# Layer-normed multi-head cross-attention with output projection, GELU and residual

A Trainium2 kernel in raw Bass, and a series of changes to it. Each change is traced through the code, then its result is given.

The kernel handles one batch in four steps, each for a unit of four heads, and overlaps neighbouring units: in step t PE forms the "st" scores of unit t, the "s" scores of unit t + 1 and the query and key projections of unit t + 2. Projected queries and keys are split into high and low parts, which DMAs stack on rows 0 to 95 of `q_stack` and `k_stack`, two slots each. The "s" scores give row maxima; "mx" writes these as shift rows 96 to 127 of `q_stack`, so that the "st" matmul subtracts them before ACT's exponential. Semaphores counted per unit order the engines and DMAs: `q_stacked` and `k_stacked` tell PE that the copies have landed, and `stack_used` tells SP that a slot has been read. ACT, DVE, Pool and PE share the remaining work of normalisation, softmax sums, output projection, GELU and residual.

## The inputs

The reference program's inputs, by name, type and shape:

~~~text
x: float32 [32, 512, 512]
ctx_1024: float32 [32, 512, 512]
L0_xattn_q_norm_g: float32 [512]
L0_xattn_q_norm_b: float32 [512]
L0_xattn_kv_norm_g: float32 [512]
L0_xattn_kv_norm_b: float32 [512]
L0_xattn_Wq: float32 [512, 512]
L0_xattn_Wk: float32 [512, 512]
L0_xattn_Wv: float32 [512, 512]
L0_xattn_Wo: float32 [512, 512]
L0_xattn_bo: float32 [512]
~~~

## The kernel

This version passes the check below. Parts that the changes do not touch are left out, as marked.

~~~python
from contextlib import ExitStack
import concourse.bass as bass
from concourse import mybir
ALU = mybir.AluOpType
ACT = mybir.ActivationFunctionType
AX_X = mybir.AxisListType.X
AX_XY = mybir.AxisListType.XY
F32 = mybir.dt.float32
F32R = mybir.dt.float32r
P = 128
D = 512
NC = D // P
HEADS = 16
DH = D // HEADS
NZ = D // DH
HU = P // DH
NU = HEADS // HU
KROWS = 3 * DH
SROW = KROWS
SHIFTS = P - SROW
SCALE = float(DH) ** -0.5
EPS = 1e-5
TERMS = ((0, 0), (0, 1), (1, 0))
PARTS = 6
CHUNKS = len(TERMS) * NC // PARTS
NGEN = 3
NSCORE = 4
OVER_BATCH = ("v", "o", "gelu", "res_add", "store", "res", "load", "ln", "la", "lv", "norm", "x", "first_res", "ob")
ORDER = {
# ... lines 30 to 86 left out
PLAN_OF_ALL = {engine: items(engine) for engine in ORDER}
PLAN = PLAN_OF_ALL
def head_rank(item):
    return 0 if item[0] in ("load", "ln", "la", "lv", "norm", "x") else 2 if item[0] == "k" else 1
def head_rank_of_scores(item):
    return 0 if item[0] in ("q", "k") else 1
PLAN_OF_HEAD = {engine: [sorted(step, key=head_rank) if s == 2 else sorted(step, key=head_rank_of_scores) if s == 3 else step
                         for s, step in enumerate(steps)]
                for engine, steps in PLAN_OF_ALL.items()}
def plan_of(b):
    return PLAN_OF_HEAD if isinstance(b, int) and b == -1 else PLAN_OF_ALL
def first_of(plan, engine, s):
    return next(kind for kind, n, part in plan[engine][s] if kind in ("q", "k"))
# ... lines 100 to 106 left out
AFTER_ST = []
for _s in range(NU):
    _last = PLAN["pe"][_s].index(("st", NC - 1, HU - 1))
    AFTER_ST.append(next(_n for _kind, _n, _part in PLAN["pe"][_s][_last:] if _kind == "pv"))
SCORES = [[(_kind, HU * _n + _part) for _kind, _n, _part in PLAN["pe"][_s] if _kind in ("st", "s")] for _s in range(NU)]
SCORE_AT = {(_s, *_item): _i for _s in range(NU) for _i, _item in enumerate(SCORES[_s])}
PER_STEP = 2 * NC * HU
GEN = []
GEN_AT = {}
for _s in range(NU):
    for _kind, _n, _part in PLAN["pe"][_s]:
        if _part == 0 and _kind in ("v", "o", "x"):
            GEN_AT[(_kind, _n)] = len(GEN)
            GEN.append((_kind, {"v": _s // (NU - 1), "o": -1, "x": 1}[_kind], _n, 2 * NC if _kind == "x" else NC))
        if _part == 0 and _kind in ("q", "k", "m", "z"):
            _off = _s + {"q": 2, "k": 2, "m": 1, "z": -1}[_kind]
            GEN_AT[(_kind, _off % NU)] = len(GEN)
            GEN.append((_kind, _off // NU, _off % NU, NU))
def bank_before(i, count, banks):
    batch, at = divmod(i, count)
    return i - banks if at >= banks else batch * count - 1 - (count - 1 - at) % banks
def build(nc, x, ctx_in, q_g, q_b, kv_g, kv_b, wq, wk, wv, wo, bo, out):
    B = x.shape[0]
    with ExitStack() as es:
        def sb(name, shape, dt=F32):
            return es.enter_context(nc.sbuf_tensor(name, shape, dt))
        def ps(name):
            return es.enter_context(nc.psum_tensor(name, [P, D], F32))
        def sem(name):
            return es.enter_context(nc.semaphore(name))
        w_hl = {n: sb(f"w_{n}", [P, 2, NC, D], F32R) for n in "qkvo"}
        q_stack = sb("q_stack", [P, 2, HU, D], F32R)
        k_stack = sb("k_stack", [P, 2, HU, D], F32R)
        q_nat = sb("q_nat", [P, 2, D], F32R)
        k_nat = sb("k_nat", [P, 2, D], F32R)
        xt = {"x": sb("xT", [P, 2, NC, D], F32R), "c": sb("cT", [P, 2, NC, D], F32R)}
        v_sb = sb("v_sb", [P, NC, D])
        probs = sb("probs", [P, NC, HU, D])
        ctx_hl = sb("ctx_hl", [P, 2, NU, D], F32R)
        ctx_n = sb("ctx_n", [P, D])
        tok = sb("tok", [P, 2 * NC, D])
        res = sb("res", [P, 2, D])
        act_out = sb("act_out", [P, D])
        bias_all = sb("bias_all", [P, D])
        z_inv = sb("z_inv", [P, NZ])
# ... lines 152 to 158 left out
        chunk_mask = sb("chunk_mask", [P, NC])
        head_mask = sb("head_mask", [P, HU])
        stats = sb("stats", [P, 8, 6])
        moments = sb("moments", [P, 8, 2])
# ... lines 163 to 173 left out
        score = [ps(f"score{i}") for i in range(NSCORE)]
        ctx_ps = ps("ctx")
        gen = [ps(f"gen{i}") for i in range(NGEN)]
        full = {k: sem(f"{k}_in_psum") for k in "vomzxqk"}
        free = {k: sem(f"{k}_out_of_psum") for k in "vomzxqk"}
        st_full = sem("st_full")
        s_full = sem("s_full")
        exp_done = sem("exp_done")
        max_done = sem("max_done")
        pv_done = sem("pv_done")
        q_hi = sem("q_hi")
        k_hi = sem("k_hi")
        x_hi = sem("x_hi")
        max_cut_done = sem("max_cut_done")
        max_copied = sem("max_copied")
        shift_rows = sem("shift_rows")
        mask_made = sem("mask_made")
        stack_used = sem("stack_used")
        q_stacked = sem("q_stacked")
        k_stacked = sem("k_stacked")
        pool_added = sem("pool_added")
        ctx_read = sem("ctx_read")
        ctx_hi = sem("ctx_hi")
        ctx_split = sem("ctx_split")
        res_loaded = [sem(f"res_loaded{i}") for i in range(2)]
        act_out_free = sem("act_out_free")
        stored = [sem(f"stored{i}") for i in range(2)]
        tile_loaded = [sem(f"tile_loaded{i}") for i in range(8)]
        ln_stats = sem("ln_stats")
        ln_aggr = sem("ln_aggr")
        ln_var = sem("ln_var")
        ln_rstd = sem("ln_rstd")
        ln_done = sem("ln_done")
        ln_shift = sem("ln_shift")
        z_inverted = sem("z_inverted")
        z_spread = sem("z_spread")
        consts = sem("consts")
# ... lines 211 to 229 left out
        out_v = out.rearrange("b (i p) d -> (b i) p d", p=P)
        def known(b):
            return isinstance(b, int)
        def raw(ap):
            return ap.bitcast(F32)
        def valid(b):
            return not known(b) or 0 <= b < B
        def wait(eng, s, value):
            assert known(value) or value.min_val > 0
            if not known(value) or value > 0:
                eng.wait_ge(s, value)
        def last(b):
            return known(b) and b == B - 1
        def last_bank(n):
            if n < 2:
                return gen[(GEN_AT[("z", NU - 1)] + 1 + n) % NGEN]
            return score[n]
        def o_bank(b, n):
            return last_bank(n) if last(b) else gen_at("o", n)
        def unit(b, s, off):
            return b + (s + off) // NU, (s + off) % NU
        def gen_at(kind, n):
            return gen[GEN_AT[(kind, n)] % NGEN]
        def gen_bank(eng, b, kind, n):
            back = bank_before(GEN_AT[(kind, n)], len(GEN), NGEN)
            while back > -3 * len(GEN):
                kind2, off, n2, per = GEN[back % len(GEN)]
                b2 = b + off + back // len(GEN)
                if valid(b2):
                    wait(eng, free[kind2], b2 * per + n2 + 1)
                    break
                back = bank_before(back, len(GEN), NGEN)
            return gen_at(kind, n)
        def score_at(s, kind, i):
            return score[(PER_STEP * s + SCORE_AT[(s, kind, i)]) % NSCORE]
        def score_bank(eng, b, s, kind, i):
            back = bank_before(PER_STEP * s + SCORE_AT[(s, kind, i)], PER_STEP * NU, NSCORE)
            while back > -2 * PER_STEP * NU:
                b2, s2 = b + back // (PER_STEP * NU), back % (PER_STEP * NU) // PER_STEP
                kind2, i2 = SCORES[s2][back % PER_STEP]
                b3, u3 = unit(b2, s2, 0 if kind2 == "st" else 1)
                if valid(b3):
                    wait(eng, exp_done if kind2 == "st" else max_done, 16 * (NU * b3 + u3) + i2 + 1)
                    break
                back = bank_before(back, PER_STEP * NU, NSCORE)
            return score_at(s, kind, i)
        def restack(eng, u, nat, stack, parts, done):
            for third, part in parts:
                eng.dma_start(raw(stack[DH * third:DH * (third + 1), u % 2, :, :]),
                              raw(nat[:, part, :])).then_inc(done, 16)
        def by_head(name, ap):
            return ap.rearrange("p (u j d) -> p u j d", j=HU, d=DH) if name in "qk" else ap
        def scaled(name, c):
            return v_sb[:, c, :] if name == "q" else tok[:, c, :]
        def by_dim(name, ap):
            return ap.rearrange("p (u d j) -> p u j d", j=HU, d=DH) if name in "qk" else ap
        def all_batches(eng, batch):
            batch(-1)
            batch(0)
            with eng.Fori(1, B - 1) as b:
                batch(b)
            batch(B - 1)
            batch(B)
        block = es.enter_context(nc.Block())
        @block.sync
        def _(sp):
            def prepare(b, s):
                if (b, s) == (-1, 1):
                    for n, (name, w) in enumerate((("q", wq), ("k", wk), ("v", wv), ("o", wo))):
                        sp.dma_start(probs[:, n], w.rearrange("(c p) n -> p c n", p=P)).then_inc(w_loaded[name], 16)
            def load_tile(b, i):
                if valid(b - 1):
                    wait(sp, full["x"], 8 * (b - 1) + i + 1)
                src = x_v[NC * b + i] if i < NC else c_v[NC * b + i - NC]
                sp.dma_start(tok[:, i, :], src).then_inc(tile_loaded[i], 16)
            def load_residual(b, i):
                if last(b):
                    wait(sp, full["x"], 8 * (B - 1) + i + 1)
                    sp.dma_start(tok[:, i, :], x_v[NC * b + i]).then_inc(tile_loaded[i], 16)
                    return
                wait(sp, stored[i % 2], 16 * (2 * b + i // 2))
                sp.dma_start(res[:, i % 2, :], x_v[NC * b + i]).then_inc(res_loaded[i % 2], 16)
            def batch(b):
                PLAN = plan_of(b)
                for s in range(NU):
                    if known(b):
                        prepare(b, s)
                    b1, u1 = unit(b, s, 1)
                    b2, u2 = unit(b, s, 2)
                    for kind, n, part in PLAN["sp"][s]:
                        if kind == "load" and valid(b + 1):
                            load_tile(b + 1, n)
                        if kind in ("rq", "rk") and valid(b2) and not (kind == "rq" and known(b) and (b, s) == (-1, 2)):
                            which = kind[1]
                            wait(sp, free[which], NU * b2 + u2 + 1)
                            wait(sp, stack_used, NU * b2 + u2 + 1)
                            if which == "q":
                                restack(sp, u2, q_nat, q_stack, ((0, 0), (1, 0), (2, 1)), q_stacked)
                            else:
                                restack(sp, u2, k_nat, k_stack, ((0, 0), (1, 1), (2, 0)), k_stacked)
                        if kind == "res" and valid(b - 1) and not last(b - 1):
                            load_residual(b - 1, 2 + n)
                        if kind == "first_res" and valid(b):
                            load_residual(b, n)
                            if last(b):
                                load_residual(b, n + 2)
                        if kind == "store" and valid(b - 1):
                            wait(sp, act_out_free, 4 * (b - 1) + n + 2)
                            src = tok[:, n, :] if last(b - 1) else res[:, n % 2, :]
                            sp.dma_start(out_v[NC * (b - 1) + n], src).then_inc(stored[n % 2], 16)
            all_batches(sp, batch)
            for i in range(2):
                sp.wait_ge(stored[i], 16 * 2 * B)
        @block.gpsimd
        def _(pool):
            pool.memset(ident[:], 0.0).then_inc(consts, 1)
            pool.memset(ones[:], 1.0).then_inc(consts, 1)
            pool.memset(minus_half[:], -0.5).then_inc(consts, 1)
            pool.memset(low_row[:], 0.0).then_inc(consts, 1)
            pool.memset(cut_sign[:], 1.0).then_inc(consts, 1)
            pool.memset(act_out[:], 0.0).then_inc(act_out_free, 1)
            pool.wait_ge(consts, 5)
            pool.affine_select(out=ident[:], in_=ident[:], compare_op=ALU.not_equal, fill=1.0, base=0,
                               pattern=[[-1, P]], channel_multiplier=1).then_inc(consts, 1)
            pool.wait_ge(consts, 6)
            pool.affine_select(out=cut_sign[:], in_=cut_sign[:], compare_op=ALU.is_ge, fill=-1.0,
                               base=SROW + SHIFTS // 2 - 1, pattern=[[0, 1]], channel_multiplier=-1).then_inc(consts, 1)
            pool.wait_ge(consts, 7)
            pool.affine_select(out=low_row[:], in_=low_row[:], compare_op=ALU.is_ge, fill=1.0,
                               base=SROW + SHIFTS // 2 - 1, pattern=[[0, 1]], channel_multiplier=-1).then_inc(consts, 1)
            def prepare(b, s):
                if (b, s) == (-1, 2):
                    pool.wait_ge(cols_ready, 1)
                    pool.wait_ge(w_loaded["q"], 16)
                    for c in range(NC):
                        pool.tensor_scalar(by_dim("q", scaled("q", c)), by_head("q", probs[:, 0, c, :]),
                                           norm_cols[:, 0, c:c + 1], None, ALU.mult).then_inc(q_scaled, 1)
                    pool.wait_ge(w_loaded["k"], 16)
                    pool.wait_ge(full["x"], NC)
                    for c in range(3, NC):
                        pool.tensor_scalar(by_dim("k", scaled("k", c)), by_head("k", probs[:, 1, c, :]),
                                           norm_cols[:, 2, c:c + 1], None, ALU.mult).then_inc(k_scaled_pool, 1)
            def add(t, n):
                c, half = n // 2, n % 2
                heads = slice(HU // 2 * half, HU // 2 * (half + 1))
                wait(pool, exp_done, 16 * t + HU * (c + 1) + 2 * (half + 1))
                wait(pool, pv_done, 4 * t + c + 2)
                if c > 0:
                    wait(pool, pool_added, 6 * t + n - 1)
                pool.tensor_tensor(probs[:, c + 1, heads], probs[:, c + 1, heads], probs[:, c, heads],
                                   ALU.add).then_inc(pool_added, 1)
            def batch(b):
                PLAN = plan_of(b)
                for s in range(NU):
                    if known(b):
                        prepare(b, s)
                    bp, up = unit(b, s, -1)
                    for kind, n, part in PLAN["pool"][s]:
# ... lines 388 to 398 left out
                        if kind == "res_add" and valid(b - 1) and not last(b - 1):
                            wait(pool, free["o"], 4 * (b - 1) + n + 1)
                            wait(pool, res_loaded[n % 2], 16 * (2 * (b - 1) + n // 2 + 1))
                            pool.tensor_tensor(res[:, n % 2], res[:, n % 2], act_out[:], ALU.add).then_inc(act_out_free, 1)
                        if kind == "split" and valid(bp):
                            wait(pool, ctx_hi, NU * bp + up + 1)
# ... lines 405 to 408 left out
        def _(act):
# ... lines 410 to 427 left out
            def prepare(b, s):
                if (b, s) == (-1, 2):
                    high_weights(0, "q", 0)
                    act.wait_ge(cols_ready, 1)
                    act.wait_ge(w_loaded["k"], 16)
                    act.wait_ge(full["x"], NC)
                    for c in range(3):
                        act.activation(by_dim("k", scaled("k", c)), by_head("k", probs[:, 1, c, :]), ACT.Identity,
                                       scale=norm_cols[:, 2, c:c + 1]).then_inc(k_scaled, 1)
                    high_weights(1, "k", 2)
                    act.wait_ge(bias_cols, 1)
                    act.wait_ge(mask_made, 2)
                if (b, s) == (-1, 3):
                    high_weights(2, "v", 2)
                    high_weights(3, "o", None)
            def batch(b):
                PLAN = plan_of(b)
                for s in range(NU):
                    t = NU * b + s
                    b1, u1 = unit(b, s, 1)
                    b2, u2 = unit(b, s, 2)
                    bp, up = unit(b, s, -1)
                    for kind, n, part in PLAN["act"][s]:
                        if kind in ("q", "k") and known(b) and kind == first_of(PLAN, "act", s):
                            prepare(b, s)
                        if kind == "st" and valid(b):
                            if n < 3 and part % 2 == 0:
                                wait(act, pool_added, 6 * (t - 1) + 2 * n + part // 2 + 1)
                            if n == 3 and part == 0:
                                wait(act, full["z"], t)
                            i = HU * n + part
                            wait(act, st_full, 16 * t + i + 1)
                            act.activation(probs[:, n, part, :], score_at(s, "st", i)[:], ACT.Exp,
# ... lines 461 to 471 left out
                        if kind == "gelu" and valid(b - 1):
                            wait(act, o_biased, 4 * (b - 1) + n + 1)
                            if not last(b - 1):
                                wait(act, act_out_free, 4 * (b - 1) + n + 1)
                            dst = v_sb[:, n, :] if last(b - 1) else act_out[:]
                            act.activation(dst, o_bank(b - 1, n)[:], ACT.Gelu).then_inc(free["o"], 1)
                        if kind == "norm" and valid(b + 1):
                            tile = tok[:, n, :]
                            wait(act, ln_shift, 8 * (b + 1) + n + 1)
                            act.activation(tile, tile, ACT.Identity, bias=neg_shift[:, n:n + 1],
                                           scale=rstd[:, n:n + 1]).then_inc(ln_done, 1)
                        if kind == "x" and valid(b + 1):
                            wait(act, full["x"], 8 * (b + 1) + n + 1)
                            act.activation(xt["x" if n < NC else "c"][:, 0, :, P * (n % NC):P * (n % NC + 1)],
                                           gen_at("x", n)[:].rearrange("p (c n) -> p c n", c=NC),
                                           ACT.Identity).then_inc(x_hi, 1)
                        if kind == "q" and valid(b2):
                            wait(act, full["q"], NU * b2 + u2 + 1)
                            wait(act, q_stacked, 48 * (NU * b2 + u2))
                            act.activation(q_nat[:, 0, :], gen_at("q", u2)[:], ACT.Identity,
                                           bias=bias_q[:, u2:u2 + 1]).then_inc(q_hi, 1)
                            if known(b) and (b, s) == (-1, 2):
                                act.wait_ge(q_hi, 1)
                                act.wait_ge(stack_used, 1)
                                restack(act, u2, q_nat, q_stack, ((0, 0), (1, 0)), q_stacked)
                                act.wait_ge(free["q"], 1)
                                act.dma_start(raw(q_stack[2 * DH:3 * DH, u2 % 2, :, :]),
                                              raw(q_nat[:, 1, :])).then_inc(q_stacked, 16)
                        if kind == "k" and valid(b2):
                            wait(act, full["k"], NU * b2 + u2 + 1)
                            wait(act, k_stacked, 48 * (NU * b2 + u2))
                            if known(b) and (b, s) == (-1, 2):
                                act.wait_ge(bias_cols, 2)
                            act.activation(k_nat[:, 0, :], gen_at("k", u2)[:], ACT.Identity,
                                           bias=bias_k[:, u2:u2 + 1]).then_inc(k_hi, 1)
                        if kind == "mh" and valid(b1):
                            wait(act, full["m"], NU * b1 + u1 + 1)
                            wait(act, free["m"], NU * b1 + u1)
                            act.activation(max_cut[SROW:P, :], gen_at("m", u1)[SROW:P, 0:P], ACT.Identity,
                                           scale=cut_sign[SROW:P, 0:1]).then_inc(max_cut_done, 1)
                        if kind == "mx" and valid(b1):
                            wait(act, free["m"], NU * b1 + u1 + 1)
                            act.activation(q_stack[SROW:P, u1 % 2, :, P * n:P * (n + 1)],
                                           raw(max_hl[SROW:P, :]).unsqueeze(1).to_broadcast([SHIFTS, HU, P]),
                                           ACT.Identity, scale=chunk_mask[SROW:P, n:n + 1]).then_inc(shift_rows, 1)
            all_batches(act, batch)
        @block.vector
        def _(dve):
            dve.memset(maxes[:], 0.0)
            dve.memset(z_inv[:], 1.0).then_inc(stack_used, 2)
            dve.wait_ge(consts, 8)
            dve.tensor_reduce(chunk_mask[:], ident[:].rearrange("p (g c) -> p c g", c=NC), AX_X,
                              ALU.add).then_inc(mask_made, 1)
            dve.tensor_reduce(head_mask[:], ident[:].rearrange("p (g h c) -> p h g c", h=HU, c=NC), AX_XY,
                              ALU.add).then_inc(mask_made, 1)
            dve.wait_ge(cols_mm, 1)
            dve.tensor_copy(norm_cols[:], score[3][:, 0:4 * NC].rearrange("p (n c) -> p n c", c=NC)).then_inc(cols_ready, 1)
            def low_weights(n, name, gain):
                for c in range(NC):
                    dve.wait_ge(w_hi, NC * n + c + 1)
                    dst, high = w_hl[name][:, 1, c, :], raw(w_hl[name][:, 0, c, :])
                    if name in "qk":
                        dve.tensor_tensor(dst, scaled(name, c), high, ALU.subtract).then_inc(w_ready, 1)
                    elif gain is None:
                        dve.tensor_tensor(dst, probs[:, n, c, :], high, ALU.subtract).then_inc(w_ready, 1)
                    else:
                        dve.scalar_tensor_tensor(out=dst, in0=probs[:, n, c, :], scalar=norm_cols[:, gain, c:c + 1], in1=high,
                                                 op0=ALU.mult, op1=ALU.subtract).then_inc(w_ready, 1)
            def bias_row_out(n):
                dve.wait_ge(bias_mm, n + 1)
                dve.tensor_copy(res[0:1, n, :].rearrange("p (u d j) -> p u j d", j=HU, d=DH),
                                score[n][0:1, :].rearrange("p (u j d) -> p u j d", j=HU, d=DH)).then_inc(bias_row, 1)
            def heads_of_stack(slot):
                dve.tensor_copy(k_stack[SROW:P, slot, :, :],
                                head_mask[SROW:P, :].unsqueeze(2).to_broadcast([SHIFTS, HU, D])).then_inc(mask_made, 1)
            def bias_column_out(n, dst):
                dve.wait_ge(bias_turned, n + 1)
                dve.tensor_copy(dst[:], score[2 + n][:, 0:NU]).then_inc(bias_cols, 1)
            def prepare(b, s):
                if (b, s) == (-1, 2):
                    bias_row_out(0)
                    low_weights(0, "q", 0)
                    bias_column_out(0, bias_q)
                    bias_row_out(1)
                    dve.wait_ge(mask_made, 2)
                    heads_of_stack(0)
                    low_weights(1, "k", 2)
                    bias_column_out(1, bias_k)
                    heads_of_stack(1)
                    dve.wait_ge(bias_cols, 2)
                if (b, s) == (-1, 3):
                    dve.wait_ge(bias_mm, 3)
                    dve.tensor_copy(bias_v[:], score[3][:, 0:NU]).then_inc(bias_cols, 1)
                    low_weights(2, "v", 2)
                    low_weights(3, "o", None)
                if (b, s) == (0, 0):
                    dve.wait_ge(bo_mm, 1)
                    dve.tensor_copy(bias_all[:], ctx_ps[:]).then_inc(bo_ready, 1)
                    dve.wait_ge(bo_ready, 1)
            def low_part(dst, psum, hi, done, bias=None):
                if bias is None:
                    dve.tensor_tensor(dst, psum, raw(hi), ALU.subtract).then_inc(done, 1)
                else:
                    dve.scalar_tensor_tensor(out=dst, in0=psum, scalar=bias, in1=raw(hi), op0=ALU.add,
                                             op1=ALU.subtract).then_inc(done, 1)
            def batch(b):
                PLAN = plan_of(b)
                for s in range(NU):
# ... lines 580 to 583 left out
                    for kind, n, part in PLAN["dve"][s]:
                        if kind in ("q", "k") and known(b) and kind == first_of(PLAN, "dve", s):
                            prepare(b, s)
                        if kind == "s" and valid(b1):
                            i = NC * n + part
                            if i == 0:
                                wait(dve, full["m"], t1 - 1)
                            wait(dve, s_full, 16 * t1 + i + 1)
                            dve.tensor_reduce(maxes[:, u1 % 2, SROW + i:SROW + i + 1], score_at(s, "s", i)[:], AX_X, ALU.max,
                                              negate=True).then_inc(max_done, 1)
                        if kind == "zt" and valid(bp):
                            wait(dve, full["z"], tp + 1)
                            wait(dve, ctx_split, tp)
                            dve.transpose(ctx_n[:], gen_at("z", up)[:]).then_inc(free["z"], 1)
                        if kind == "zr" and valid(bp):
                            wait(dve, free["z"], tp + 1)
                            dve.reciprocal(z_inv[:], ctx_n[:].rearrange("p (b c) -> p b c", c=DH)[:, :, 0]).then_inc(z_inverted, 1)
                        if kind == "zb" and valid(bp):
                            wait(dve, z_inverted, tp + 1)
                            dve.transpose(ctx_n[:].rearrange("p (b c) -> p b c", c=DH),
                                          z_inv[:].unsqueeze(2).to_broadcast([P, NZ, DH])).then_inc(z_spread, 1)
                        if kind == "cn" and valid(bp):
                            wait(dve, z_spread, tp + 1)
# ... lines 607 to 630 left out
                        if kind == "ob" and valid(b - 1):
# ... lines 632 to 634 left out
                            for i in range(max(n - 1, 0), NC if n == NC - 1 else n):
                                if last(b - 1):
                                    wait(dve, free["o"], 4 * (b - 1) + i + 1)
                                    wait(dve, tile_loaded[i], 16 * (B + 1))
                                    dve.tensor_tensor(tok[:, i, :], tok[:, i, :], v_sb[:, i, :],
                                                      ALU.add).then_inc(act_out_free, 1)
                        if kind == "q" and valid(b2):
                            wait(dve, q_hi, t2 + 1)
# ... lines 643 to 648 left out
                        if kind == "md" and valid(b1):
                            wait(dve, max_done, 16 * (t1 + 1))
                            dve.tensor_reduce(maxes[:, u1 % 2, SROW + SHIFTS // 2:P],
                                              maxes[:, u1 % 2, SROW:SROW + SHIFTS // 2].unsqueeze(2), AX_X,
                                              ALU.max).then_inc(max_copied, 1)
                        if kind == "ml" and valid(b1):
                            wait(dve, max_cut_done, t1 + 1)
                            wait(dve, shift_rows, NC * t1)
                            dve.scalar_tensor_tensor(out=max_hl[SROW:P, :], in0=gen_at("m", u1)[SROW:P, 0:P],
                                                     scalar=low_row[SROW:P, 0:1], in1=raw(max_cut[SROW:P, :]),
# ... lines 659 to 661 left out
        def _(pe):
            pe.wait_ge(consts, 8)
            pe.wait_ge(cols_loaded, 16 * 4)
            pe.matmul(score[3][:, 0:4 * NC], norm_rows[:], ident[0:4 * NC, 0:4 * NC], start=True, stop=True,
                      is_transpose=True).then_inc(cols_mm, 1)
            def bias_row_chunk(n, name, shift, c):
                if c == 0:
                    pe.wait_ge(w_loaded[name], 16)
                mm = pe.matmul(score[n][0:1, :], norm_cols[:, shift, c:c + 1], probs[:, n, c, :], start=(c == 0),
                               stop=(c == NC - 1))
                if c == NC - 1:
                    mm.then_inc(bias_mm, 1)
            def bias_column(n):
                pe.wait_ge(bias_row, n + 1)
                for u in range(NU):
                    mm = pe.matmul(score[2 + n][:, u:u + 1], res[0:1, n, P * u:P * (u + 1)],
                                   ones[0:1, 0:1], start=True, stop=True)
                mm.then_inc(bias_turned, 1)
            def prepare(kind, b, s):
                if (kind, b, s) == ("q", -1, 2):
                    for c in range(NC):
                        bias_row_chunk(1, "k", 3, c)
                    bias_column(0)
                    pe.wait_ge(w_hi, NC)
                if (kind, b, s) == ("k", -1, 2):
                    bias_column(1)
                    pe.wait_ge(w_hi, 2 * NC)
                if (kind, b, s) == ("q", -1, 3):
                    pe.wait_ge(w_loaded["v"], 16)
                    pe.wait_ge(bias_cols, 2)
                    for u in range(NU):
                        for c in range(NC):
                            mm = pe.matmul(score[3][:, u:u + 1], probs[:, 2, c, P * u:P * (u + 1)],
                                           norm_cols[:, 3, c:c + 1], start=(c == 0), stop=(c == NC - 1))
                    mm.then_inc(bias_mm, 1)
                if (kind, b, s) == ("v", -1, 3):
                    pe.wait_ge(bias_cols, 3)
                    pe.wait_ge(w_loaded["o"], 16)
                    pe.wait_ge(bo_loaded, 16)
                    for u in range(NU):
                        pe.matmul(ctx_ps[:, :], bias_v[:, u:u + 1].to_broadcast([P, P]), probs[:, 3, u, :],
                                  start=(u == 0), stop=False)
                    pe.matmul(ctx_ps[:, :], ones[0:1, :], bias_all[0:1, :], start=False, stop=True).then_inc(bo_mm, 1)
                if kind == "v" and b + s // (NU - 1) == 0:
                    pe.wait_ge(w_ready, 12)
                if (kind, b, s) == ("st", 0, 0):
                    pe.wait_ge(mask_made, 4)
                    pe.wait_ge(bo_ready, 1)
                    pe.wait_ge(w_ready, 16)
            def last_products(tiles, chunks):
                for n in tiles:
                    for part, (hs, hm) in enumerate(TERMS):
                        for c in chunks:
                            mm = pe.matmul(last_bank(n)[:, :], ctx_hl[:, hs, c, P * n:P * (n + 1)],
                                           w_hl["o"][:, hm, c, :], start=(part == 0 and c == 0),
                                           stop=(part == len(TERMS) - 1 and c == NC - 1))
                    if NC - 1 in chunks:
                        mm.then_inc(full["o"], 1)
            def row_sums(bank, chunks):
                for i, c in enumerate(chunks):
                    for j in range(HU):
                        mm = pe.matmul(bank[DH * j:DH * (j + 1), :], ones[:, 0:DH], probs[:, c, j, :], start=(i == 0),
                                       stop=(i == len(chunks) - 1))
                mm.then_inc(full["z"], 1)
            def product(bank, stationary, moving, part):
                for i in range(CHUNKS * part, CHUNKS * (part + 1)):
                    (hs, hm), c = TERMS[i // NC], i % NC
                    mm = pe.matmul(bank[:, :], stationary(hs, c), moving(hm, c), start=(i == 0),
                                   stop=(i == len(TERMS) * NC - 1))
                return mm
            def batch(b):
                PLAN = plan_of(b)
                for s in range(NU):
                    b1, u1 = unit(b, s, 1)
                    b2, u2 = unit(b, s, 2)
                    bp, up = unit(b, s, -1)
                    t, t1, t2, tp = NU * b + s, NU * b1 + u1, NU * b2 + u2, NU * bp + up
                    for kind, n, part in PLAN["pe"][s]:
                        if kind in ("q", "k") and part == 0 and known(b) and kind == first_of(PLAN, "pe", s):
                            prepare("q", b, s)
                        if kind in ("v", "st", "k") and (n, part) == (0, 0) and known(b):
                            prepare(kind, b, s)
                        if kind == "st" and valid(b):
                            i = HU * n + part
                            if i == 0:
                                wait(pe, shift_rows, NC * (t + 1))
                            pe.matmul(score_bank(pe, b, s, "st", i)[:, :], k_stack[:, s % 2, part, P * n:P * (n + 1)],
                                      q_stack[:, s % 2, part, :], start=True, stop=True).then_inc(st_full, 1)
                        if kind == "s" and valid(b1):
                            i = NC * n + part
                            if i == 0:
                                wait(pe, q_stacked, 48 * (t1 + 1))
                                wait(pe, k_stacked, 48 * (t1 + 1))
                            pe.matmul(score_bank(pe, b, s, "s", i)[:, :], q_stack[0:KROWS, u1 % 2, n, P * part:P * (part + 1)],
                                      k_stack[0:KROWS, u1 % 2, n, :], start=True, stop=True).then_inc(s_full, 1)
                        if (kind, n) == ("pv", 0) and last(b) and s == NU - 1:
                            wait(pe, ctx_split, NU * B - 2)
                            for kind2, count in (("z", NU * B - 1), ("m", NU * B), ("q", NU * B), ("k", NU * B),
                                                 ("x", 2 * NC * B), ("v", NC * B), ("o", NC * (B - 1))):
                                wait(pe, free[kind2], count)
                            last_products((0, 1), (0, 1))
                        if (kind, n) == ("pv", 1) and last(b) and s == NU - 1:
                            wait(pe, exp_done, 16 * NU * B)
                            row_sums(gen_at("z", NU - 1), range(NC))
                        if kind == "pv" and valid(b):
                            wait(pe, exp_done, 16 * t + 8 * n + 8)
                            if n == 0:
                                wait(pe, ctx_read, t)
                            if s == 0:
                                wait(pe, free["v"], 4 * b + 2 * n + 2)
                            for c in (2 * n, 2 * n + 1):
                                for j in range(HU):
                                    lo = P * s + DH * j
                                    mm = pe.matmul(ctx_ps[DH * j:DH * (j + 1), :], v_sb[:, c, lo:lo + DH],
                                                   probs[:, c, j, :], start=(c == 0), stop=(c == NC - 1))
                                    if n == AFTER_ST[s] and c % 2 == 0 and j == 0:
                                        mm.then_inc(stack_used, 1)
                                mm.then_inc(pv_done, 1)
                        if kind == "z" and valid(bp):
# ... lines 781 to 810 left out
                        if kind == "x" and valid(b + 1):
                            bank = gen_bank(pe, b, "x", n)
                            wait(pe, ln_done, 8 * (b + 1) + n + 1)
                            for c in range(NC):
                                mm = pe.matmul(bank[:, P * c:P * (c + 1)],
                                               tok[:, n, P * c:P * (c + 1)], ident[:], start=True,
                                               stop=True, is_transpose=True)
                            mm.then_inc(full["x"], 1)
                            if known(b) and b == -1 and n >= NC:
                                if n == NC:
                                    pe.wait_ge(cols_ready, 1)
                                bias_row_chunk(0, "q", 1, n - NC)
                        if kind in ("q", "k") and valid(b2):
                            bank = gen_bank(pe, b, kind, u2) if part == 0 else gen_at(kind, u2)
                            if part == 0 and u2 == 0:
                                wait(pe, free["x"], 8 * b2 + (NC if kind == "q" else 2 * NC))
                            src = xt["x" if kind == "q" else "c"]
                            if known(b) and (b, s) == (-1, 2) and CHUNKS * part == 2 * NC:
# ... lines 829 to 833 left out
                        if kind == "m" and valid(b1):
                            bank = gen_bank(pe, b, "m", u1)
                            wait(pe, max_copied, t1 + 1)
                            pe.matmul(bank[:, 0:P],
                                      maxes[:, u1 % 2, :], ident[:], start=True, stop=True,
                                      is_transpose=True).then_inc(full["m"], 1)
            all_batches(pe, batch)
_INS = ["x", "ctx_1024", "L0_xattn_q_norm_g", "L0_xattn_q_norm_b", "L0_xattn_kv_norm_g", "L0_xattn_kv_norm_b",
        "L0_xattn_Wq", "L0_xattn_Wk", "L0_xattn_Wv", "L0_xattn_Wo", "L0_xattn_bo"]
def kernel(**inputs):
# ... lines 844 to 848 left out
    for name in _INS:
        a = np.ascontiguousarray(inputs[name])
        arrays[f"in_{name}"] = a
        args.append(nc.dram_tensor(f"in_{name}", a.shape, mybir.dt.from_np(a.dtype), kind="ExternalInput").ap())
    shape = arrays["in_x"].shape
    args.append(nc.dram_tensor("out_0", shape, F32, kind="ExternalOutput").ap())
# ... lines 855 to 858 left out
~~~

## The check

Each version is built for the chip and then run in the instruction-level simulator with its race detector on. The run must end, and the outputs must be finite and agree with the reference within bounds. A version can fail by a data race (a PSUM bank conflict among them), a semaphore race, a deadlock, NaN or inf, wrong values, a read of memory that it has not written, or a refusal by the build. The simulator fills memory that was never written with NaN and refuses most reads of bytes that still belong to an earlier tile.

## Change 1, to the kernel above

~~~diff
--- before.py
+++ after.py
@@ -127,6 +127,7 @@
     return i - banks if at >= banks else batch * count - 1 - (count - 1 - at) % banks
 def build(nc, x, ctx_in, q_g, q_b, kv_g, kv_b, wq, wk, wv, wo, bo, out):
     B = x.shape[0]
+    zero_rows = nc.dram_tensor("zero_rows", (SHIFTS, HU * D), F32).ap()
     with ExitStack() as es:
         def sb(name, shape, dt=F32):
             return es.enter_context(nc.sbuf_tensor(name, shape, dt))
@@ -189,6 +190,8 @@
         shift_rows = sem("shift_rows")
         mask_made = sem("mask_made")
         stack_used = sem("stack_used")
+        zeros_stored = sem("zeros_stored")
+        rows_cleared = [sem(f"rows_cleared{i}") for i in range(2)]
         q_stacked = sem("q_stacked")
         k_stacked = sem("k_stacked")
         pool_added = sem("pool_added")
@@ -295,6 +298,8 @@
         def _(sp):
             def prepare(b, s):
                 if (b, s) == (-1, 1):
+                    sp.wait_ge(act_out_free, 1)
+                    sp.dma_start(zero_rows.rearrange("r (c n) -> (r c) n", n=D), act_out[:]).then_inc(zeros_stored, 16)
                     for n, (name, w) in enumerate((("q", wq), ("k", wk), ("v", wv), ("o", wo))):
                         sp.dma_start(probs[:, n], w.rearrange("(c p) n -> p c n", p=P)).then_inc(w_loaded[name], 16)
             def load_tile(b, i):
@@ -319,6 +324,12 @@
                     for kind, n, part in PLAN["sp"][s]:
                         if kind == "load" and valid(b + 1):
                             load_tile(b + 1, n)
+                        if kind == "rq" and valid(b2):
+                            if known(b) and (b, s) == (-1, 2):
+                                sp.wait_ge(zeros_stored, 16)
+                            wait(sp, stack_used, NU * b2 + u2 + 1)
+                            sp.dma_start(raw(q_stack[SROW:P, u2 % 2, :, :]),
+                                         zero_rows.rearrange("r (c n) -> r c n", n=D)).then_inc(rows_cleared[u2 % 2], 16)
                         if kind in ("rq", "rk") and valid(b2) and not (kind == "rq" and known(b) and (b, s) == (-1, 2)):
                             which = kind[1]
                             wait(sp, free[which], NU * b2 + u2 + 1)
@@ -326,6 +337,7 @@
                             if which == "q":
                                 restack(sp, u2, q_nat, q_stack, ((0, 0), (1, 0), (2, 1)), q_stacked)
                             else:
+                                wait(sp, stack_used, NU * b2 + u2 + 1)
                                 restack(sp, u2, k_nat, k_stack, ((0, 0), (1, 1), (2, 0)), k_stacked)
                         if kind == "res" and valid(b - 1) and not last(b - 1):
                             load_residual(b - 1, 2 + n)
@@ -751,9 +763,10 @@
                             i = NC * n + part
                             if i == 0:
                                 wait(pe, q_stacked, 48 * (t1 + 1))
+                                wait(pe, rows_cleared[u1 % 2], 16 * (NU // 2 * b1 + u1 // 2 + 1))
                                 wait(pe, k_stacked, 48 * (t1 + 1))
-                            pe.matmul(score_bank(pe, b, s, "s", i)[:, :], q_stack[0:KROWS, u1 % 2, n, P * part:P * (part + 1)],
-                                      k_stack[0:KROWS, u1 % 2, n, :], start=True, stop=True).then_inc(s_full, 1)
+                            pe.matmul(score_bank(pe, b, s, "s", i)[:, :], q_stack[:, u1 % 2, n, P * part:P * (part + 1)],
+                                      k_stack[:, u1 % 2, n, :], start=True, stop=True).then_inc(s_full, 1)
                         if (kind, n) == ("pv", 0) and last(b) and s == NU - 1:
                             wait(pe, ctx_split, NU * B - 2)
                             for kind2, count in (("z", NU * B - 1), ("m", NU * B), ("q", NU * B), ("k", NU * B),
~~~

The change clears `q_stack[SROW:P]` for each unit by a DMA from a zeroed DRAM tensor, and lets the "s" matmuls contract over all 128 rows. Two things are to be checked: whether each clear falls between the slot's last "st" read and its next "mx" write, and whether `k_stack[SROW:P]` is written in each slot before an "s" matmul reads it.

`stack_used` starts at 2 from DVE's memset and gains 1 per unit, on the "pv" matmul that `AFTER_ST` places behind `("st", NC - 1, HU - 1)`. For unit T the clear awaits T + 1, so units 0 to T - 2 have signalled. Matmuls complete in program order, hence the slot's last "st" reads are over. PE's first "s" of unit T then waits for `rows_cleared[u1 % 2]` at 16 times T // 2 + 1, that slot's clears. From "s" the chain runs over `s_full`, `max_done`, `max_copied`, `full["m"]` and `max_cut_done` to "ml", whose `max_hl` "mx" spreads. Each clear falls between. SP passes `sp.wait_ge(zeros_stored, 16)` before the first clear, so the source is written.

`heads_of_stack(0)` precedes `bias_column_out(1, bias_k)` in DVE's FIFO. PE passes `pe.wait_ge(bias_cols, 2)` at the first "q" or "k" of step (-1, 3), which `head_rank_of_scores` sorts ahead of "s". For slot 1, unit 0's sixteen "s" matmuls share four score banks, so `score_bank` makes PE wait on `max_done`, raised by reductions behind `heads_of_stack(1)`. The mask rows are finite, and zero times them adds nothing.

Verdict: it passes the check.

Result: the version passed the check.

## Change 2, on top of change 1

~~~diff
--- before.py
+++ after.py
@@ -191,7 +191,7 @@
         mask_made = sem("mask_made")
         stack_used = sem("stack_used")
         zeros_stored = sem("zeros_stored")
-        rows_cleared = [sem(f"rows_cleared{i}") for i in range(2)]
+        rows_cleared = sem("rows_cleared")
         q_stacked = sem("q_stacked")
         k_stacked = sem("k_stacked")
         pool_added = sem("pool_added")
@@ -329,11 +329,10 @@
                                 sp.wait_ge(zeros_stored, 16)
                             wait(sp, stack_used, NU * b2 + u2 + 1)
                             sp.dma_start(raw(q_stack[SROW:P, u2 % 2, :, :]),
-                                         zero_rows.rearrange("r (c n) -> r c n", n=D)).then_inc(rows_cleared[u2 % 2], 16)
+                                         zero_rows.rearrange("r (c n) -> r c n", n=D)).then_inc(rows_cleared, 16)
                         if kind in ("rq", "rk") and valid(b2) and not (kind == "rq" and known(b) and (b, s) == (-1, 2)):
                             which = kind[1]
                             wait(sp, free[which], NU * b2 + u2 + 1)
-                            wait(sp, stack_used, NU * b2 + u2 + 1)
                             if which == "q":
                                 restack(sp, u2, q_nat, q_stack, ((0, 0), (1, 0), (2, 1)), q_stacked)
                             else:
@@ -763,7 +762,7 @@
                             i = NC * n + part
                             if i == 0:
                                 wait(pe, q_stacked, 48 * (t1 + 1))
-                                wait(pe, rows_cleared[u1 % 2], 16 * (NU // 2 * b1 + u1 // 2 + 1))
+                                wait(pe, rows_cleared, 16 * (t1 + 1))
                                 wait(pe, k_stacked, 48 * (t1 + 1))
                             pe.matmul(score_bank(pe, b, s, "s", i)[:, :], q_stack[:, u1 % 2, n, P * part:P * (part + 1)],
                                       k_stack[:, u1 % 2, n, :], start=True, stop=True).then_inc(s_full, 1)
~~~

The change replaces the two `rows_cleared` semaphores by one counted over all units, and removes the shared `stack_used` wait ahead of the restacks. Two things are to be checked: whether `rows_cleared` at `16 * (t1 + 1)` means that this unit's clear has fully landed, and whether each restack still follows a `stack_used` wait for its unit.

The clears of units 0 and 1 are SP's "rq" items in steps (-1, 2) and (-1, 3). Their waits on `stack_used` ask for 1 and 2, and `dve.memset(z_inv[:], 1.0).then_inc(stack_used, 2)` supplies both at once. SP does not wait for the first clear to land before it issues the second. Each clear spans 32 rows, so 16 engines post one increment each, and 32 increments on `rows_cleared` can be under way together. For unit 0 PE waits for `16 * (t1 + 1)`, which is 16. The Trainium skill, page "DMA: Bandwidth & Descriptors", states that with two DMAs in flight on one semaphore the later one's early engines can fill the count. Eight increments from each clear make 16 with half of slot 0's shift rows uncleared. The wait has more than one set of increments that meets it, which is a semaphore race.

An "rq" restack follows the clear's wait for the same `u2` in the same pass, and "rk" has its own. Those waits hold; the count does not.

Verdict: it fails with a semaphore race.

Result: the version failed with a semaphore race.

~~~text
SemaphoreRace: PE (I-3568) waits for semaphore $128 rows_cleared >= 16, which can be met by SP (I-73) (incremented it to 16) and also by SP (I-75) (incremented it to 32): on hardware the wait may pass after either.
~~~

## Change 3, on top of change 1

~~~diff
--- before.py
+++ after.py
@@ -333,7 +333,6 @@
                         if kind in ("rq", "rk") and valid(b2) and not (kind == "rq" and known(b) and (b, s) == (-1, 2)):
                             which = kind[1]
                             wait(sp, free[which], NU * b2 + u2 + 1)
-                            wait(sp, stack_used, NU * b2 + u2 + 1)
                             if which == "q":
                                 restack(sp, u2, q_nat, q_stack, ((0, 0), (1, 0), (2, 1)), q_stacked)
                             else:
~~~

The change removes the `stack_used` wait shared by the "rq" and "rk" restacks, keeping the one before the clear and the one in the "rk" branch. Two things are to be checked: whether the clear's wait precedes every "rq" restack that SP issues for the same unit, and whether the "rk" branch's own wait covers every `k_stack` rewrite.

For an "rq" item SP first enters `if kind == "rq" and valid(b2):`, which executes `wait(sp, stack_used, NU * b2 + u2 + 1)` and issues the clear. The restack block follows in the same pass with the same `b2` and `u2`, under that condition and one exclusion more. Every "rq" restack from SP has therefore passed the wait, and the count only grows. For unit 5 the value is 6: 2 from DVE's memset and 4 from units 0 to 3. Unit 3 is the last to read slot 1, and its signal sits on a "pv" matmul behind its last "st". In the excluded step (-1, 2) ACT issues the copies behind `act.wait_ge(stack_used, 1)`.

An "rk" item goes to the `else` branch, where `wait(sp, stack_used, NU * b2 + u2 + 1)` stands directly before `restack(sp, u2, k_nat, k_stack, ((0, 0), (1, 1), (2, 0)), k_stacked)`. Unit T - 2 read its `k_stack` slot in "s" one step before its "st", and matmuls complete in program order, so T + 1 covers both. The removed wait asked for no value that these waits do not ask for.

Verdict: it passes the check.

Result: the version passed the check.

## Change 4, on top of change 3

~~~diff
--- before.py
+++ after.py
@@ -329,7 +329,7 @@
                                 sp.wait_ge(zeros_stored, 16)
                             wait(sp, stack_used, NU * b2 + u2 + 1)
                             sp.dma_start(raw(q_stack[SROW:P, u2 % 2, :, :]),
-                                         zero_rows.rearrange("r (c n) -> r c n", n=D)).then_inc(rows_cleared[u2 % 2], 16)
+                                         zero_rows.rearrange("r (c n) -> r c n", n=D)).then_inc(q_stacked, 16)
                         if kind in ("rq", "rk") and valid(b2) and not (kind == "rq" and known(b) and (b, s) == (-1, 2)):
                             which = kind[1]
                             wait(sp, free[which], NU * b2 + u2 + 1)
~~~

The change makes the DMA that clears `q_stack[SROW:P]` increment `q_stacked` instead of `rows_cleared[u2 % 2]`, and leaves all waits as they are. Two things are to be checked: whether PE's waits on `rows_cleared` can be satisfied, and whether the `q_stacked` thresholds in steps of 48 still mean that the awaited unit's restack copies have landed.

PE's first "s" of unit 0 waits for `rows_cleared[0]` at 16. The clear was what raised that semaphore, and it now raises `q_stacked`, so PE would stand there for good. The other queues run on until they need PE. In step (-1, 3) `head_rank_of_scores` sorts "q" and "k" ahead of "s", so PE first finishes unit 1's query product, and ACT goes on with `full["q"]` at 2.

ACT's next line for unit 1 is `wait(act, q_stacked, 48 * (NU * b2 + u2))`, threshold 48. It meant that unit 0's three copies, 16 each, had landed and no longer read `q_nat`. Now unit 0's clear adds 16, and so does unit 1's clear, whose `stack_used` value of 2 the DVE memset has already supplied. Five DMAs can put 80 on `q_stacked`, and 48 of these can be the two clears and one copy. ACT would then overwrite `q_nat[:, 0, :]` while another copy reads it. The wait can be met by different sets of increments: a semaphore race, reached ahead of the standstill.

Verdict: it fails with a semaphore race.

Result: the version failed with a semaphore race.

~~~text
SemaphoreRace: Activation (I-1103) waits for semaphore $130 q_stacked >= 48, which can be met by Activation (I-1081) (incremented it to 16), Activation (I-1082) (incremented it to 32), Activation (I-1084) (incremented it to 48) and also by Activation (I-1084) (incremented it to 48), SP (I-73) (incremented it to 64), SP (I-75) (incremented it to 80): on hardware the wait may pass after either.
~~~

## Change 5, on top of change 3

~~~diff
--- before.py
+++ after.py
@@ -191,7 +191,6 @@
         mask_made = sem("mask_made")
         stack_used = sem("stack_used")
         zeros_stored = sem("zeros_stored")
-        rows_cleared = [sem(f"rows_cleared{i}") for i in range(2)]
         q_stacked = sem("q_stacked")
         k_stacked = sem("k_stacked")
         pool_added = sem("pool_added")
@@ -329,7 +328,7 @@
                                 sp.wait_ge(zeros_stored, 16)
                             wait(sp, stack_used, NU * b2 + u2 + 1)
                             sp.dma_start(raw(q_stack[SROW:P, u2 % 2, :, :]),
-                                         zero_rows.rearrange("r (c n) -> r c n", n=D)).then_inc(rows_cleared[u2 % 2], 16)
+                                         zero_rows.rearrange("r (c n) -> r c n", n=D)).then_inc(q_stacked, 16)
                         if kind in ("rq", "rk") and valid(b2) and not (kind == "rq" and known(b) and (b, s) == (-1, 2)):
                             which = kind[1]
                             wait(sp, free[which], NU * b2 + u2 + 1)
@@ -498,7 +497,7 @@
                                            ACT.Identity).then_inc(x_hi, 1)
                         if kind == "q" and valid(b2):
                             wait(act, full["q"], NU * b2 + u2 + 1)
-                            wait(act, q_stacked, 48 * (NU * b2 + u2))
+                            wait(act, q_stacked, 64 * (NU * b2 + u2))
                             act.activation(q_nat[:, 0, :], gen_at("q", u2)[:], ACT.Identity,
                                            bias=bias_q[:, u2:u2 + 1]).then_inc(q_hi, 1)
                             if known(b) and (b, s) == (-1, 2):
@@ -761,8 +760,7 @@
                         if kind == "s" and valid(b1):
                             i = NC * n + part
                             if i == 0:
-                                wait(pe, q_stacked, 48 * (t1 + 1))
-                                wait(pe, rows_cleared[u1 % 2], 16 * (NU // 2 * b1 + u1 // 2 + 1))
+                                wait(pe, q_stacked, 64 * (t1 + 1))
                                 wait(pe, k_stacked, 48 * (t1 + 1))
                             pe.matmul(score_bank(pe, b, s, "s", i)[:, :], q_stack[:, u1 % 2, n, P * part:P * (part + 1)],
                                       k_stack[:, u1 % 2, n, :], start=True, stop=True).then_inc(s_full, 1)
~~~

The change drops `rows_cleared`, counts each clear on `q_stacked`, and moves the ACT and PE waits on that semaphore to 64 per unit. Two things are to be checked: whether `q_stacked` at `64 * (t1 + 1)` means that all four of that unit's DMAs have landed, and whether ACT's wait ensures that the previous unit's copies have finished reading `q_nat`.

Four DMAs now count for unit 0: ACT's three copies and SP's clear, 16 each, 64 together. Unit 1's clear is SP's "rq" item in step (-1, 3). It stands ahead of that item's wait on `free["q"]` and needs `stack_used` at 2, which DVE's memset supplied at the start. So SP can issue it while unit 0's DMAs are under way, and five DMAs bring `q_stacked` to 80. PE's first "s" of unit 0 waits for `64 * (t1 + 1)`, which is 64. Both clears and two copies make 64 with one third of `q_stack[0:KROWS]` missing; three copies and unit 0's clear make 64 as well. The wait is met by different sets of increments, a semaphore race.

ACT's wait for unit 1 is `64 * (NU * b2 + u2)`, again 64, over the same five DMAs. It could pass with a copy still reading `q_nat[:, 0, :]`, which ACT then overwrites. Both places rest on one count, which the early clear makes ambiguous.

Verdict: it fails with a semaphore race.

Result: the version failed with a semaphore race.

~~~text
SemaphoreRace: PE (I-3575) waits for semaphore $128 q_stacked >= 64, which can be met by Activation (I-1081) (incremented it to 16), Activation (I-1082) (incremented it to 32), Activation (I-1084) (incremented it to 48), SP (I-73) (incremented it to 64) and also by Activation (I-1082) (incremented it to 32), Activation (I-1084) (incremented it to 48), SP (I-73) (incremented it to 64), SP (I-75) (incremented it to 80): on hardware the wait may pass after either.
~~~
